# A change to a kernel

A Trainium2 kernel in Tile. Each change is traced through the code before it is run; then its result is given, and at the end why.

## The inputs

The reference program's inputs, by name, type and shape:

~~~text
L0_attn_x: float32 [1, 4096, 256]
L0_attn_Wq: float32 [256, 256]
L0_attn_bq: float32 [256]
L0_attn_Wk: float32 [256, 256]
L0_attn_bk: float32 [256]
L0_attn_Wv: float32 [256, 256]
L0_attn_bv: float32 [256]
L0_attn_Wo: float32 [256, 256]
L0_attn_bo: float32 [256]
L0_attn_dp_w1: float32 [256, 128]
L0_attn_dp_b1: float32 [128]
L0_attn_ln_g: float32 [128]
L0_attn_ln_b: float32 [128]
L0_attn_dp_w2: float32 [128, 1]
L0_attn_dp_b2: float32 [1]
L0_attn_g_w1: float32 [1, 16]
L0_attn_g_b1: float32 [16]
L0_attn_g_w2: float32 [16, 1]
L0_attn_g_b2: float32 [1]
L0_ffn_w_shared_in: float32 [256, 512]
L0_ffn_w_shared_out: float32 [256, 256]
L0_ffn_w1_shared: float32 [256, 512]
L0_ffn_w2: float32 [8, 256, 256]
L0_ffn_w_gate: float32 [256, 8]
L0_ffn_gate_bias: float32 [8]
L0_c: float32 [1, 256]
L0_wmod: float32 [256, 1536]
L1_attn_Wq: float32 [256, 256]
L1_attn_Wk: float32 [256, 256]
L1_attn_Wv: float32 [256, 256]
L1_attn_Wb: float32 [256, 4]
L1_attn_Wgamma: float32 [256, 4]
L1_attn_rot_logit: float32 [4]
L1_attn_conv_q: float32 [256, 4]
L1_attn_conv_k: float32 [256, 4]
L1_attn_conv_v: float32 [256, 4]
L1_attn_o_norm_w: float32 [64]
L1_attn_Wo: float32 [256, 256]
L1_attn_frac_conv_w: float32 [4, 256, 2]
L1_attn_frac_gate_w: float32 [256, 1]
L1_attn_frac_gate_b: float32 [1]
L1_attn_mixer_norm_w: float32 [256]
L1_ffn_weight_q: int8 [256, 256]
L1_ffn_weight_scale: float32 [256]
L1_ffn_bias: float32 [256]
L1_c: float32 [1, 256]
L1_wmod: float32 [256, 1536]
~~~

## The kernel

This version passes the check below. Parts that the changes do not touch are left out, as marked.

~~~python
from contextlib import ExitStack
import concourse.bass as bass
import concourse.tile as tile
from concourse import mybir
from concourse._compat import with_exitstack
F32 = mybir.dt.float32
F32R = mybir.dt.float32r
BF16 = mybir.dt.bfloat16
I8 = mybir.dt.int8
I32 = mybir.dt.int32
AF = mybir.ActivationFunctionType
ALU = mybir.AluOpType
AX = mybir.AxisListType
PSUM = bass.MemoryType.PSUM
P = 128
S = 4096
C = 256
NT = S // P
NB = S // 512
MASKED = -1e30
LN_EPS = 1e-5
V_N = 16 * 17 + 15
AHEAD = 4
HIGH = -4096
ROUND = 12582912.0
K_ID = 0
K_ONE = K_ID + P
K_RANK = K_ONE + 1
K_N = K_RANK + 8
C_QK = 0
C_KQ = C_QK + P
C_N = C_KQ + P
D_INC = 0
D_CH = D_INC + P
D_EYE = D_CH + 4
D_N = D_EYE + 16 * 32
LEAD = 26
RATE = 14 / 15
KEPT = 9
def _constants():
# ... lines 41 to 60 left out
    trig = np.concatenate([np.cos(ang), np.sin(ang)], axis=1).astype(f)
    return {"const_k": k, "const_causal": causal, "const_delta": delta, "const_trig": trig}
def _straightest(low, high):
    path, n = [float(low[0])], len(low) - 1
    while len(path) <= n:
        x, y = len(path) - 1, path[-1]
        least, most, at_least, at_most = -1e9, 1e9, n, n
        for z in range(x + 1, n + 1):
            a, b = (low[z] - y) / (z - x), (high[z] - y) / (z - x)
            if a > most:
                at, slope = at_most, most
                break
            if b < least:
                at, slope = at_least, least
                break
            if a >= least:
                least, at_least = a, z
            if b <= most:
                most, at_most = b, z
        else:
            at, slope = at_least, max(least, 0.0)
        path += [y + slope * (w - x) for w in range(x + 1, at + 1)]
    return path
class _Net:
    def __init__(self, ctx, tc, a, out):
        self.ctx, self.tc, self.nc, self.a, self.out = ctx, tc, tc.nc, a, out
        self.n = 0
    def t(self, pool, shape, tag, dt=F32, bufs=None):
        self.n += 1
        more = {} if bufs is None else {"bufs": bufs}
        return pool.tile(shape, dt, tag=tag, name=f"{tag}_{self.n}", **more)
    def rows(self, pool, vec, n, tag):
        t = self.t(pool, [P, n], tag)
        self.nc.sync.dma_start(out=t, in_=vec.partition_broadcast(P))
        return t
    def cols(self, pool, vec, n, tag):
        t = self.t(pool, [P, n], tag)
        self.nc.sync.dma_start(out=t, in_=vec.rearrange("(k p) -> p k", p=P))
        return t
    def weight(self, pool, w, n, tag):
        t = self.t(pool, [P, 2, n], tag)
        self.nc.sync.dma_start(out=t, in_=w.rearrange("(k p) n -> p k n", p=P))
        return t
    def power(self, pool, src, n, tag):
        r = self.t(pool, [P, n], tag)
        self.nc.gpsimd.tensor_tensor(r, src, self.mhalf[:, 0:n], ALU.pow)
        return r
    def normed(self, pool, x, tag):
        nc = self.nc
# ... lines 110 to 121 left out
    def transposed(self, psum, tag, src, outs, scale, bias):
        nc = self.nc
        for k in range(2):
            ps = self.t(psum, [P, 512], tag)
            for s in range(4):
                nc.tensor.transpose(
                    ps[:, s * P : (s + 1) * P], src[:, s, k * P : (k + 1) * P], self.ident
                )
            nc.scalar.activation(
                outs[k], ps, AF.Identity, bias=bias[:, k : k + 1], scale=scale[:, k : k + 1]
            )
    def mm(self, out, lhsT, rhs, start=True, skip=False):
        self.tc.keep_in_program_order(
            self.nc.tensor.matmul(out, lhsT, rhs, start=start, stop=True, skip_group_check=skip)
        )
    def setup(self):
        nc, a = self.nc, self.a
        self.const = cp = self.ctx.enter_context(self.tc.tile_pool(name="const", bufs=1))
        self.k = self.t(cp, [P, K_N], "k")
        nc.sync.dma_start(out=self.k, in_=a["const_k"])
        self.ident = self.k[:, K_ID : K_ID + P]
        self.identb = self.t(cp, [P, P], "identb", BF16)
        nc.vector.tensor_copy(self.identb, self.ident)
        self.mhalf = self.t(cp, [P, 8], "mhalf")
        nc.vector.memset(self.mhalf, -0.5)
        with self.tc.tile_pool(name="modw", bufs=2) as wp, self.tc.tile_pool(
# ... lines 148 to 150 left out
    def modulation(self, layer, wp, pp):
# ... lines 152 to 161 left out
        ps = self.t(pp, [P, 8], "pc")
        for n, part in enumerate((0, 1, 3, 4)):
            for ch in range(2):
                for k in range(2):
# ... lines 166 to 177 left out
        for part, name in ((2, "ga"), (5, "gb"), (3, "sbr"), (4, "cbr")):
            if layer == 0 and part in (3, 4):
                continue
            pr = self.t(pp, [P, C], "pr")
# ... lines 182 to 188 left out
            elif name == "cbr":
                nc.vector.tensor_scalar(row, pr, 1.0, None, ALU.add)
            else:
                g = self.t(wp, [P, C], "g")
                nc.vector.tensor_copy(g, pr)
# ... lines 194 to 200 left out
            m[name] = row
        return m
    def attention(self):
        nc, tc, a = self.nc, self.tc, self.a
        ap_ = self.ctx_attn
        self.vall = self.t(ap_, [P, NT, V_N], "vall")
        self.kts = [[self.t(ap_, [P, S], f"kt{i}{p}", F32R) for p in range(2)] for i in range(2)]
        for pair in self.kts:
            for kt in pair:
                nc.gpsimd.memset(kt.bitcast(F32), 1.0)
        nc.gpsimd.memset(self.vall, 1.0)
        dp = self.ctx.enter_context(tc.tile_pool(name="halves", bufs=1, space=bass.MemoryType.DRAM))
        self.kd = self.t(dp, [3 * C, S], "kd")
        self.qd = self.t(dp, [3 * C, S], "qd")
        causal = self.t(ap_, [P, C_N], "causal", BF16)
        nc.gpsimd.dma_start(out=causal, in_=a["const_causal"])
        self.masks = []
        for at in (C_QK, C_KQ):
            four = self.t(ap_, [P, 4, P], f"mask{at}", BF16)
            nc.vector.tensor_copy(four, causal[:, at : at + P].unsqueeze(1).to_broadcast([P, 4, P]))
            self.masks.append(four)
        self.mxs = [self.t(ap_, [P, 4, 4, 2 + NB], f"mx{i}") for i in range(2)]
        for m in self.mxs:
            nc.gpsimd.memset(m, MASKED)
        steps = [(0, T) for T in range(4)]
        for g in range(3):
            steps += [(g, 7), (g + 1, 0), (g, 6), (g + 1, 1), (g, 5), (g, 4), (g + 1, 2), (g + 1, 3)]
        self.steps = steps + [(3, T) for T in (7, 6, 5, 4)]
        with ExitStack() as c:
            e = c.enter_context
            self.qp = e(tc.tile_pool(name="q", bufs=AHEAD))
            self.rowp = e(tc.tile_pool(name="rowp", bufs=2))
            self.ps_m = e(tc.tile_pool(name="ps_m", bufs=2, space=PSUM))
            self.order_maxima()
            self.attn_inputs()
            self.pexp = e(tc.tile_pool(name="pexp", bufs=10))
            self.small = e(tc.tile_pool(name="asmall", bufs=2))
            self.ps_e = e(tc.tile_pool(name="ps_e", bufs=3, space=PSUM))
            self.ps_o = e(tc.tile_pool(name="ps_o", bufs=1, space=PSUM))
            self.interleave()
    def order_maxima(self):
        steps = self.steps
        self.halves_of = [2 * (4 * T + 3) for _, T in steps]
        order = []
        for k, n in enumerate(self.halves_of):
            order += [(k, False)] * 3 + ([(k - 1, True)] if k else []) + [(k, False)] * (n - 3)
        order.append((len(steps) - 1, True))
        self.order = order
        self.need = [order.index((k, True)) + 1 for k in range(len(steps))]
        self.first = [order.index((k, False)) for k in range(len(steps))] + [len(order)]
        self.streams, self.q, self.done = {}, {}, 0
    def ahead(self, upto):
        while self.done < upto:
            k, _ = self.order[self.done]
            if k not in self.streams:
                self.streams[k] = iter(self.maxima(*self.steps[k], k))
            next(self.streams[k])()
            self.done += 1
    def interleave(self):
        steps, need, first, order, ahead = self.steps, self.need, self.first, self.order, self.ahead
        start = [sum(self.halves_of[:k]) for k in range(len(steps) + 1)]
        last = {g: max(i for i, step in enumerate(steps) if step[0] == g) for g, _ in steps}
        low, high = [self.done] * (start[-1] + 1), [len(order)] * (start[-1] + 1)
        for k in range(len(steps)):
            for at in range(max(start[k] - 4, 0), len(low)):
                low[at] = max(low[at], need[k])
            for at in range(start[k], start[k + 1] + 1):
                loaded = k + AHEAD - (k > 0 and at < start[k] + 4)
                high[at] = min(high[at], first[min(loaded, len(steps))])
        pace = _straightest(low, [max(h, l) for h, l in zip(high, low)])
        self.load_keys(1)
        values, tail = None, None
        for i, (g, T) in enumerate(steps):
            if i and i + AHEAD - 1 < len(steps):
                self.load_queries(*steps[i + AHEAD - 1])
            for of, at in last.items():
                if at == i - 1 and of + 2 < 4:
                    self.load_keys(of + 2)
            ahead(need[i])
            for n, (logits, made) in enumerate(self.weighted(g, T)):
                for half in range(2):
                    logits[half]()
                    ahead(round(pace[start[i] + 2 * n + half + 1]))
                    if half and tail is not None:
                        tail()
                        tail = None
                    if values is not None:
                        tail = values(half) or tail
                values = made
        values(0)
        values(1)()
    def load_keys(self, g, b=None):
        cols = slice(0, S) if b is None else slice(512 * b, 512 * (b + 1))
        for h in range(4):
            pair, par = divmod(h, 2)
            r = 48 * (4 * g + h)
            self.nc.sync.dma_start(
                out=self.kts[g % 2][pair][64 * par : 64 * par + 48, cols].bitcast(F32),
                in_=self.kd[r : r + 48, cols],
            )
    def load_queries(self, g, T):
        cols = slice(512 * T, 512 * (T + 1))
        qs = [self.t(self.qp, [P, 512], f"q{pair}", F32R) for pair in range(2)]
        for h in range(4):
            pair, par = divmod(h, 2)
            r = 48 * (4 * g + h)
            self.nc.sync.dma_start(
                out=qs[pair][64 * par : 64 * par + 48, :].bitcast(F32), in_=self.qd[r : r + 48, cols]
            )
        self.q[g, T] = qs
    def attn_inputs(self):
        nc, tc, a = self.nc, self.tc, self.a
        m = self.mods[0]
        gate = self.t(self.ctx_attn, [P, NT], "gate")
        with tc.tile_pool(name="aw", bufs=1) as wp, tc.tile_pool(name="ain", bufs=2) as ip, tc.tile_pool(
            name="aps", bufs=4, space=PSUM
        ) as pp:
# ... lines 318 to 343 left out
            for b in range(NB):
                x4 = self.t(ip, [P, 4, C], "x4")
                nc.sync.dma_start(out=x4, in_=xs[:, 4 * b : 4 * b + 4, :])
                self.normed(ip, x4, "a")
                cols = slice(512 * b, 512 * (b + 1))
                hT = self.t(ip, [P, 2, 512], "hT")
                self.transposed(pp, "ps", x4, [hT[:, k, :] for k in range(2)], m["ca"], m["sa"])
# ... lines 351 to 369 left out
                for s2 in range(2):
# ... lines 371 to 377 left out
                    for s in range(2):
                        nc.vector.tensor_tensor(
                            self.values(4 * b + 2 * s2 + s),
                            ps[:, s, :].rearrange("p (h d) -> p h d", d=16),
                            bv.rearrange("p (h d) -> p h d", d=16),
# ... lines 383 to 398 left out
                pd = self.t(pp, [16, 512], "ps")
                nc.tensor.matmul(pd, w2b, gel, start=True, stop=True)
                g16 = self.t(ip, [16, 512], "g16", bufs=1)
                nc.scalar.activation(g16, pd, AF.Gelu, bias=gbias, scale=gw1)
                pg = self.t(pp, [P, 4], "ps")
                for s in range(4):
                    nc.tensor.matmul(
                        pg[:, s : s + 1], g16[:, s * P : (s + 1) * P], gw2, start=True, stop=True
                    )
                nc.vector.tensor_copy(glog[:, 4 * b : 4 * b + 4], pg)
                if 1 <= b <= AHEAD:
                    self.load_queries(*self.steps[b - 1])
                self.ahead(min(self.first[min(b, AHEAD)], self.first[AHEAD] * b // (NB - 1)))
            nc.scalar.activation(gate, glog, AF.Tanh, bias=gb2)
            for n in range(NT):
                v = self.values(n)
                nc.gpsimd.tensor_scalar(v, v, gate[:, n : n + 1], 1.0, ALU.mult, ALU.mult)
    def values(self, n):
        return self.vall[:, n, 0 : 16 * 17].rearrange("p (h d) -> p h d", d=17)[:, :, 0:16]
    def maxima(self, g, T, k):
        nc = self.nc
        kts, qs = self.kts[g % 2], self.q[g, T]
        mx = self.mxs[k % 2]
        pieces = []
        def add(pair, tiles, reduced, masked=False):
            ps = []
            def piece():
                ps.append(self.t(self.ps_m, [P, 2, 512], "m"))
                if masked:
                    for par in range(2):
                        self.mm(
                            ps[0][:, par, :], self.identb, self.masks[0].rearrange("p s k -> p (s k)"), skip=True
                        )
                for s, at, lo, w in tiles:
                    for par in range(2):
                        rows = slice(64 * par, 64 * par + 48)
                        self.mm(
                            ps[0][:, par, at : at + w],
                            qs[pair][rows, s * P : (s + 1) * P],
                            kts[pair][rows, lo : lo + w],
                            start=not masked,
                            skip=masked,
                        )
                reduced(ps[0])
            pieces.append(piece)
        def largest(pair, s, at, w, col):
            def reduced(ps):
                nc.vector.tensor_reduce(
                    mx[:, 2 * pair : 2 * pair + 2, s, col], ps[:, :, at : at + w], AX.X, ALU.max
                )
            return reduced
        def diagonal(pair):
            def reduced(ps):
                nc.vector.tensor_reduce(
                    mx[:, 2 * pair : 2 * pair + 2, :, 0],
                    ps.rearrange("p h (s k) -> p h s k", k=P),
                    AX.X,
                    ALU.max,
                )
            return reduced
        for pair in range(2):
            add(pair, [(s, P * s, 512 * T + P * s, P) for s in range(4)], diagonal(pair), masked=True)
            def both(ps, pair=pair):
                largest(pair, 1, 0, P, 1)(ps)
                largest(pair, 3, P, 3 * P, 1)(ps)
# ... lines 464 to 469 left out
        def halves():
            nm = self.t(self.rowp, [P, 4, 4], "nm")
            nc.vector.tensor_reduce(nm, mx[:, :, :, 0 : 2 + T], AX.X, ALU.max, negate=True)
            hi = pad[:, :, :, 0].rearrange("p s h -> p h s")
            nc.vector.tensor_scalar(hi.bitcast(I32), nm.bitcast(I32), HIGH, None, ALU.bitwise_and)
            nc.vector.tensor_tensor(pad[:, :, :, 1].rearrange("p s h -> p h s"), nm, hi, ALU.subtract)
        last = pieces[-1]
        pieces[-1] = lambda: (last(), halves())
        def queries():
            ps = self.t(self.ps_m, [P, 2, 512], "m")
            for s in range(4):
                self.mm(ps[0:8, 0, s * P : (s + 1) * P], pad[:, s].rearrange("p h z -> p (h z)"), self.ident)
            rows = self.t(self.rowp, [8, 512], "mrow")
            nc.scalar.copy(rows, ps[0:8, 0, :])
            for h in range(4):
                pair, par = divmod(h, 2)
                nc.sync.dma_start(
                    out=qs[pair][64 * par + 48 : 64 * par + 50, :].bitcast(F32), in_=rows[2 * h : 2 * h + 2, :]
                )
        pieces.append(queries)
        return pieces
    def weighted(self, g, T):
        nc = self.nc
        kts, qs = self.kts[g % 2], self.q.pop((g, T))
        po = self.t(self.ps_o, [P, 512], "o")
        units = [((j, 0, 512),) for j in range(4 * T)]
        units.append(tuple((4 * T + r, P * r, P) for r in range(4)))
        units.append(((4 * T, P, 384), (4 * T + 2, 384, P)))
        units.append(((4 * T + 1, 256, 256),))
        def times_values(n, es, half):
            parts, at = [], 0
            for j, lo, w in units[n]:
                parts.append((j, lo, w, at))
                at += w
            if len(parts) == 1:
                j, lo, w, at = parts[0]
                parts = [(j, lo, w // 2, at), (j, lo + w // 2, w // 2, at + w // 2)]
            some = parts[: len(parts) // 2] if half == 0 else parts[len(parts) // 2 :]
            for i, (j, lo, w, at) in enumerate(some):
                for h in range(4):
                    head = 17 * (4 * g + h)
                    self.mm(
                        po[32 * h : 32 * h + 32, lo : lo + w],
                        self.vall[:, j, head : head + 32],
                        es[h][:, at : at + w],
                        start=(n == 0 and i == 0 and half == 0),
                        skip=True,
                    )
            if half == 0 or n + 1 < len(units):
                return None
            ot = self.t(self.small, [P, 512], "ot")
            nc.scalar.copy(ot, po)
            return lambda: self.divided(g, T, ot)
        def logits(n, es, pair):
            masked = n == 4 * T
            pss = [self.t(self.ps_e, [P, 512], "e") for _ in range(2)]
            if masked:
                for ps in pss:
                    self.mm(ps, self.identb, self.masks[1].rearrange("p s k -> p (s k)"), skip=True)
            at = 0
            for j, lo, w in units[n]:
                for par, ps in enumerate(pss):
                    rows = slice(64 * par, 64 * par + 50)
                    self.mm(
                        ps[:, at : at + w],
                        kts[pair][rows, j * P : (j + 1) * P],
                        qs[pair][rows, lo : lo + w],
                        start=not masked,
                        skip=masked,
                    )
                at += w
            for ps in pss:
                e = self.t(self.pexp, [P, 512], "e")
                nc.scalar.activation(e[:, 0:at], ps[:, 0:at], AF.Exp)
                es.append(e)
        for n in range(len(units)):
            es = []
            yield (
                [lambda n=n, es=es, pair=pair: logits(n, es, pair) for pair in range(2)],
                lambda half, n=n, es=es: times_values(n, es, half),
            )
    def divided(self, g, T, ot):
        nc = self.nc
        ps = self.t(self.ps_m, [P, 2, 512], "m")
        pt = ps[:, 0, :].rearrange("p (s h d) -> p s h d", h=4, d=32)
        for s in range(4):
            self.tc.keep_in_program_order(
                nc.tensor.transpose(pt[:, s].rearrange("p h d -> p (h d)"), ot[:, s * P : (s + 1) * P], self.ident)
            )
        rec = self.t(self.small, [P, 4, 4], "rec")
        nc.vector.reciprocal(rec, pt[:, :, :, 16])
        nc.vector.tensor_tensor(
            self.o[:, 4 * T : 4 * T + 4, 64 * g : 64 * (g + 1)].rearrange("p s (h d) -> p s h d", d=16),
            pt[:, :, :, 0:16],
            rec.unsqueeze(3).to_broadcast([P, 4, 4, 16]),
            ALU.mult,
        )
    def mixture(self):
        nc, tc = self.nc, self.tc
        with ExitStack() as c:
            e = c.enter_context
            self.mw = e(tc.tile_pool(name="mw", bufs=1))
            self.ms = e(tc.tile_pool(name="ms", bufs=2))
            self.pa = e(tc.tile_pool(name="mpa", bufs=4, space=PSUM))
            self.pb = e(tc.tile_pool(name="mpb", bufs=4, space=PSUM))
# ... lines 575 to 577 left out
            for b in range(NB):
                ahead = self.before_experts(b + 1) if b + 1 < NB else []
                slots = [0, 0, 1, 2, 3, 5, 7, 7, 9, 10, 10, 11, 12, 13, 14, 15, 16, 17]
                for n, f in enumerate(self.experts(b)):
                    f()
                    while ahead and slots[-len(ahead)] <= n:
                        ahead.pop(0)()
    def halves(self, full, high, low, ordered=True):
        nc = self.nc
        cut = self.t(self.ms, [P, 512], "cut")
        ins = nc.vector.tensor_scalar(cut.bitcast(I32), full.bitcast(I32), HIGH, None, ALU.bitwise_and)
        if ordered:
            self.dv(ins)
        nc.scalar.copy(high, cut)
        nc.gpsimd.tensor_tensor(low, full, cut, ALU.subtract)
    def mixture_weights(self):
# ... lines 594 to 597 left out
        def load(b):
            nc.sync.dma_start(out=self.x[:, 4 * b : 4 * b + 4, :], in_=xs[:, 4 * b : 4 * b + 4, :])
# ... lines 600 to 610 left out
        for name, tag in (("L0_ffn_w_shared_in", "wsi"), ("L0_ffn_w1_shared", "w1s")):
# ... lines 612 to 614 left out
            for k in range(2):
                self.halves(full[:, k], t[:, 0, k], t[:, 1, k], ordered=False)
            w["in"].append(t)
        w["so"] = self.weight(wp, a["L0_ffn_w_shared_out"], C, "wso")
        nc.gpsimd.tensor_tensor(
# ... lines 620 to 623 left out
        for k in range(2):
            for e in range(0, 8, 2):
                es = slice(e, e + 2)
                full = self.t(self.ms, [P, 2, C], "w2f")
                nc.sync.dma_start(
                    out=full,
                    in_=a["L0_ffn_w2"][es, k * P : (k + 1) * P, :].rearrange("e p c -> p e c"),
                )
                nc.vector.tensor_tensor(full, full, gb2, ALU.mult)
                parts = (full, w["2"][:, 0, k, es], w["2"][:, 1, k, es])
                self.halves(*(t.rearrange("p e c -> p (e c)") for t in parts), ordered=False)
        for b in range(1, NB):
            load(b)
    def before_experts(self, b):
# ... lines 638 to 644 left out
        wd = self.t(sp, [P, 4, 8], "wd")
        self.hidden = (hid0, hid1, wd) if b == 0 else self.hidden
        self.following = (hid0, hid1, wd)
        st = self.t(sp, [P, 4, 6], "st")
# ... lines 649 to 652 left out
        def biased(b):
            if b < NB:
                x4 = self.x[:, 4 * b : 4 * b + 4, :]
                nc.gpsimd.tensor_tensor(x4, x4, w["bo"].unsqueeze(1).to_broadcast([P, 4, C]), ALU.add)
        def attended(k):
            ps = self.t(self.pa, [P, 512], "a")
            for s in range(4):
                self.tp(ps[:, s * P : (s + 1) * P], self.o[:, 4 * b + s, k * P : (k + 1) * P], self.ident)
            nc.scalar.copy(oT[:, k, :], ps)
            if k == 0 and b == 0:
                biased(0)
        def projected(half):
            ps = self.t(self.pa, [P, 2, C], "a")
            for s2 in range(2):
                s = 2 * half + s2
                for k in range(2):
                    self.mma(ps[:, s2, :], oT[:, k, s * P : (s + 1) * P], w["o"][:, k, :], k, 2)
            xh = x4[:, 2 * half : 2 * half + 2, :]
            self.dv(nc.vector.tensor_tensor(xh, ps, xh, ALU.add))
            for s in (2 * half, 2 * half + 1):
                self.dv(nc.vector.bn_stats(st[:, s, :], x4[:, s, :]))
        def statistics():
            for s in range(4):
                self.dv(nc.vector.bn_aggr(mv[:, s, :], st[:, s, :]))
            ve = self.t(sp, [P, 4], "ve")
            self.dv(nc.vector.tensor_scalar(ve, mv[:, :, 1], LN_EPS, None, ALU.add))
            nc.gpsimd.tensor_tensor(rs, ve, self.mhalf[:, 0:4], ALU.pow)
            biased(b + 1)
        def applied():
            self.dv(nc.vector.scalar_tensor_tensor(nm, mv[:, :, 0], -1.0, rs, ALU.mult, ALU.mult))
            for s in range(4):
                nc.scalar.activation(
                    xn[:, s, :], x4[:, s, :], AF.Identity, bias=nm[:, s : s + 1], scale=rs[:, s : s + 1]
                )
        def by_channel(k):
            ps = self.t(self.pa, [P, 512], "a")
            for s in range(4):
                self.tp(ps[:, s * P : (s + 1) * P], xn[:, s, k * P : (k + 1) * P], self.ident)
            nc.scalar.activation(
                hT[:, k, :], ps, AF.Identity, bias=m["sb"][:, k : k + 1], scale=m["cb"][:, k : k + 1]
            )
            self.halves(hT[:, k], hs[:, 0, k], hs[:, 1, k])
        def wide(t):
            return t.unsqueeze(2).to_broadcast([P, 4, 8])
        def gate():
            pg = self.t(self.pa, [P, 4, 8], "a")
# ... lines 699 to 708 left out
            ex = self.t(sp, [P, 4, 8], "ex")
            nc.scalar.activation(ex, lg, AF.Exp)
            self.ex = ex
        def chosen():
# ... lines 713 to 720 left out
            for n in range(2):
# ... lines 722 to 725 left out
                self.dv(nc.vector.tensor_tensor(one, one, rank, ALU.mult))
                first = self.t(sp, [P, 4], f"first{n}")
                self.dv(nc.vector.tensor_reduce(first, one, AX.X, ALU.max))
                self.dv(nc.vector.tensor_tensor(one, one, wide(first), ALU.is_equal))
                if n == 0:
                    left = self.t(sp, [P, 4, 8], "left")
                    self.dv(nc.vector.scalar_tensor_tensor(left, one, -2.0, pr, ALU.mult, ALU.add))
                    picked = one
                else:
                    self.dv(nc.vector.tensor_tensor(picked, picked, one, ALU.add))
            self.dv(nc.vector.tensor_tensor(wd, pr, picked, ALU.mult))
        sums = {}
        def hidden(i, hc, second):
            sums[second] = ps = self.t(self.pa, [P, 512], "a")
            cols = slice(second * C + hc * P, second * C + (hc + 1) * P)
            products = [(k, wi, hi) for k in range(2) for wi, hi in ((0, 0), (0, 1), (1, 0))]
            for n, (k, wi, hi) in enumerate(products):
                self.mma(ps, w["in"][i][:, wi, k, cols], hs[:, hi, k, :], n, len(products))
            if not second:
                return
            sl = self.t(sp, [P, 512], "sl")
            nc.scalar.activation(sl, sums[0], AF.Silu)
            if i == 0:
                self.dv(nc.vector.tensor_tensor(hid0[:, hc, :], ps, sl, ALU.mult))
                return
            self.dv(nc.vector.tensor_tensor(sl, ps, sl, ALU.mult))
            self.halves(sl, hid1[:, 0, hc], hid1[:, 1, hc])
# ... lines 753 to 774 left out
        def shared(x, rows):
            ps = self.t(self.pb, [P, C], "b")
            for k in range(2):
                self.mma(ps, hid0[:, k, rows], w["so"][:, k, :], k, 2)
            self.dv(nc.vector.tensor_tensor(x, ps, x, ALU.add))
# ... lines 780 to 801 left out
    def layer1(self):
        nc, tc, a = self.nc, self.tc, self.a
        with ExitStack() as c:
            e = c.enter_context
            self.wp = wp = e(tc.tile_pool(name="lw", bufs=1))
            self.sp = e(tc.tile_pool(name="ls", bufs=2))
            self.kept = e(tc.tile_pool(name="lk", bufs=KEPT))
            self.dp = e(tc.tile_pool(name="ld", bufs=2, space=bass.MemoryType.DRAM))
            self.pf = e(tc.tile_pool(name="lf", bufs=4, space=PSUM))
            self.pw = e(tc.tile_pool(name="lpw", bufs=1, space=PSUM))
# ... lines 812 to 823 left out
            def alone(b):
                while self.solved < b + 1:
                    next(front, None)
                    self.solving()
# ... lines 828 to 831 left out
            for at in back:
# ... lines 833 to 835 left out
                while ahead >= 1.0:
                    next(front, None)
                    ahead -= 1.0
    def stream(self, parts):
        waiting = []
        def later(n, f, quiet=False):
            waiting.append([n, f, quiet])
        def due(step):
            for w in waiting:
                w[0] -= step
            while any(w[0] <= 0 for w in waiting):
                w = next(w for w in waiting if w[0] <= 0)
                waiting.remove(w)
                w[1]()
                if not w[2]:
                    yield None
        for at in parts(later):
            yield at
            yield from due(1)
        while waiting:
            yield from due(1)
    def layer1_weights(self):
# ... lines 858 to 865 left out
        for src, lo, hi in (("Wb", 0, 4), ("Wgamma", 4, 8), ("frac_gate_w", 8, 9)):
# ... lines 867 to 907 left out
        for half in range(2):
# ... lines 909 to 956 left out
        def statistics(ss):
            for s in ss:
                self.dv(nc.vector.bn_stats(st[:, s, :], x4[:, s, :]))
            for s in ss:
                self.dv(nc.vector.bn_aggr(mv[:, s, :], st[:, s, :]))
        def roots():
            ve = self.t(sp, [P, 4], "nve")
            self.dv(nc.vector.tensor_scalar(ve, mv[:, :, 1], LN_EPS, None, ALU.add))
            nc.gpsimd.tensor_tensor(rs, ve, self.mhalf[:, 0:4], ALU.pow)
        def apply():
            self.dv(nc.vector.scalar_tensor_tensor(nm, mv[:, :, 0], -1.0, rs, ALU.mult, ALU.mult))
            self.xn = xn = self.t(sp, [P, 4, C], "nxn", bufs=1)
            for s in range(4):
                nc.scalar.activation(
                    xn[:, s, :], x4[:, s, :], AF.Identity, bias=nm[:, s : s + 1], scale=rs[:, s : s + 1]
                )
        return [lambda: statistics((0, 1)), lambda: statistics((2, 3)), roots, apply]
    def tp(self, out, src, ident):
        self.tc.keep_in_program_order(self.nc.tensor.transpose(out, src, ident))
    def dv(self, ins):
        self.tc.keep_in_program_order(ins)
    def mma(self, out, lhsT, rhs, k, n):
        self.tc.keep_in_program_order(
            self.nc.tensor.matmul(out, lhsT, rhs, start=(k == 0), stop=(k == n - 1))
        )
# ... lines 982 to 1024 left out
        for par in range(2):
# ... lines 1026 to 1058 left out
        by = [self.t(sp, [P, 8, 32, 2], f"by{z}", bufs=1) for z in range(2)]
# ... lines 1060 to 1075 left out
        def turned():
            t = self.t(sp, [P, 8, 64], "turned", bufs=1)
            self.dv(
                nc.vector.tensor_tensor(t[:, :, 0:32], by[0][:, :, :, 0], by[1][:, :, :, 1], ALU.subtract)
            )
            self.dv(nc.vector.tensor_tensor(t[:, :, 32:64], by[1][:, :, :, 0], by[0][:, :, :, 1], ALU.add))
            self.dv(nc.vector.tensor_tensor(rot8, rot8, t, ALU.add))
            kept["sq"] = t
            nc.scalar.activation(t, rot8, AF.Square)
# ... lines 1085 to 1131 left out
        def mixed():
            self.dv(nc.vector.scalar_tensor_tensor(mixer, mixer, rg, w["gmw"], ALU.mult, ALU.mult))
            x = self.x[:, 4 * b + s, :]
            nc.gpsimd.tensor_tensor(x, mixer, x, ALU.add)
# ... lines 1136 to 1142 left out
        ps = [self.t(self.pf, [P, 2, 2, P], "f") for _ in range(2)]
# ... lines 1144 to 1156 left out
    def products(self, n, later):
# ... lines 1158 to 1161 left out
        ps = [self.t(self.pf, [P, 2, P], "f") for _ in range(2)]
        for pair in range(2):
# ... lines 1164 to 1166 left out
        L = self.t(sp, [P, 4, P], "L", bufs=1)
        for par in range(2):
# ... lines 1169 to 1178 left out
    def solve(self, b, later):
        nc, sp, w, Ls = self.nc, self.sp, self.w, self.Ls
        T = self.t(sp, [P, 16, 32], "T", bufs=1)
        nc.scalar.copy(T.rearrange("p m r -> p (m r)"), w["masks"][:, D_EYE:])
        def column(j):
# ... lines 1184 to 1194 left out
            self.dv(nc.vector.tensor_tensor(below, below, step[:, 0:m, 0:n], ALU.subtract))
        def last():
            column(30)
            dU = self.t(self.dp, [4, 4, 4, 32, 32], "dU")
# ... lines 1199 to 1210 left out
        def begin():
            self.columns = [lambda j=j: column(j) for j in range(30)] + [last]
        later(8, begin, quiet=True)
    def solving(self, n=2):
        for f in self.columns[:n]:
            f()
        self.columns = self.columns[n:]
# ... lines 1218 to 1238 left out
    def from_inverse(self, n):
        nc, kept = self.nc, self.tiles[n]
        U = self.U[n % 6]
        ps = self.t(self.pf, [P, 4, P], "f")
# ... lines 1243 to 1303 left out
        ps = [self.t(self.pf, [P, 2, P], "f") for _ in range(2)]
        for pair in range(2):
# ... lines 1306 to 1311 left out
        for par, ps in enumerate(ps):
# ... lines 1313 to 1317 left out
        po = self.t(self.pw, [P, 2, 512], "o")
# ... lines 1319 to 1358 left out
    def normed_outputs(self, n):
        nc, kept = self.nc, self.tiles[n]
        o = kept["o"]
        self.dv(
            nc.vector.tensor_tensor(
                o.rearrange("p (a b) d -> p b a d", b=2),
                kept.pop("po")[:, :, 0:128].rearrange("p b (a d) -> p b a d", d=64),
                kept.pop("ro").rearrange("p (a b) -> p b a", b=2).unsqueeze(3).to_broadcast([P, 2, 2, 64]),
                ALU.mult,
            )
        )
    def outputs_by_channel(self, n):
        nc, kept = self.nc, self.tiles[n]
        ps = self.t(self.pf, [P, 2, P], "f")
        for k in range(2):
            self.tp(ps[:, k, :], kept["o"][:, 2 * k : 2 * k + 2, :].rearrange("p h d -> p (h d)"), self.ident)
        oT = self.t(self.sp, [P, 2, P], "oT")
        nc.scalar.copy(oT, ps)
        kept["oT"] = oT
    def projected(self, n):
        kept = self.tiles[n]
        kept["px"] = ps = self.t(self.pf, [P, C], "f")
        for k in range(2):
            self.mma(ps, kept["oT"][:, k, :], self.w["o"][:, k, :], k, 2)
    def added(self, n):
        nc, sp, kept = self.nc, self.sp, self.tiles[n]
        x = self.x[:, n, :]
        self.dv(nc.vector.tensor_tensor(x, kept.pop("px"), x, ALU.add))
        st = self.t(sp, [P, 6], "yst")
        kept["mv"] = mv = self.t(sp, [P, 2], "ymv")
        self.dv(nc.vector.bn_stats(st, x))
        self.dv(nc.vector.bn_aggr(mv, st))
        ve = self.t(sp, [P, 1], "yve")
        nc.gpsimd.tensor_scalar(ve, mv[:, 1:2], LN_EPS, None, ALU.add)
        kept["rs"] = self.power(sp, ve, 1, "yrs")
    def moved(self, n):
        nc, sp, kept, m = self.nc, self.sp, self.tiles[n], self.mods[1]
        x = self.x[:, n, :]
        kept["y"] = y = self.t(sp, [P, C], "y", bufs=1)
        mean = kept.pop("mv")[:, 0:1]
        self.dv(nc.vector.scalar_tensor_tensor(y, x, mean, m["cbr"], ALU.subtract, ALU.mult))
        self.dv(nc.vector.scalar_tensor_tensor(y, y, kept.pop("rs"), m["sbr"], ALU.mult, ALU.add))
        nc.gpsimd.tensor_tensor(x, x, self.w["bgo"], ALU.add)
        am = self.t(sp, [P, 1], "am")
        self.dv(nc.vector.tensor_reduce(am, y, AX.X, ALU.max, apply_absolute_value=True))
        kept["xs"] = xs = self.t(sp, [P, 1], "xs", bufs=3)
        self.dv(nc.vector.tensor_scalar(xs, am, 1e-6, 1.0 / 127.0, ALU.max, ALU.mult))
    def rounded(self, n):
        nc, sp, kept = self.nc, self.sp, self.tiles[n]
        y = kept.pop("y")
        rq = self.t(sp, [P, 1], "rq")
        self.dv(nc.vector.reciprocal(rq, kept["xs"]))
        self.dv(nc.vector.tensor_scalar(y, y, rq, -128.0, ALU.mult, ALU.max))
        self.dv(nc.vector.tensor_scalar(y, y, 127.0, ROUND, ALU.min, ALU.add))
        kept["xq"] = xq = self.t(sp, [P, C], "xq", BF16)
        self.dv(nc.vector.tensor_scalar(xq, y, ROUND, None, ALU.subtract))
    def rounded_by_channel(self, n):
        nc, kept = self.nc, self.tiles[n]
        ps = self.t(self.pf, [P, 2, P], "f", BF16)
        for k in range(2):
            self.tp(ps[:, k, :], kept["xq"][:, k * P : (k + 1) * P], self.identb)
        kept["xT"] = xT = self.t(self.sp, [P, 2, P], "xT", BF16)
        nc.scalar.copy(xT, ps)
    def multiplied(self, n):
        kept = self.tiles[n]
        kept["pz"] = ps = self.t(self.pf, [P, C], "f")
        for k in range(2):
            self.mma(ps, kept["xT"][:, k, :], self.w["qT"][:, k, :], k, 2)
    def stored(self, n):
        nc, kept = self.nc, self.tiles.pop(n)
        x = self.x[:, n, :]
        z = self.t(self.sp, [P, C], "z", bufs=1)
        self.dv(
            nc.vector.scalar_tensor_tensor(z, kept["pz"], kept["xs"], self.w["wsg"], ALU.mult, ALU.mult)
        )
        nc.gpsimd.tensor_tensor(x, x, z, ALU.add)
        nc.sync.dma_start(out=self.out.rearrange("o (n p) c -> n p (o c)", p=P)[n], in_=x)
@with_exitstack
def two_layers(ctx: ExitStack, tc: tile.TileContext, a: dict, out: bass.AP):
    net = _Net(ctx, tc, a, out)
    net.setup()
    with tc.tile_pool(name="heads", bufs=1) as hp:
        net.o = net.t(hp, [P, NT, C], "o")
        with tc.tile_pool(name="attn", bufs=1) as ap_:
            net.ctx_attn = ap_
            net.attention()
        xp = ctx.enter_context(tc.tile_pool(name="x", bufs=1, side="right"))
        net.x = net.t(xp, [P, NT, C], "x")
        net.mixture()
    net.layer1()
_OUTS = [((1, S, C), "float32")]
def kernel(**inputs):
# ... lines 1451 to 1456 left out
    for name, v in given.items():
# ... lines 1458 to 1461 left out
        args[name] = nc.dram_tensor(
# ... lines 1463 to 1465 left out
    out = nc.dram_tensor("out_0_dram", shape, mybir.dt.from_np(_np.dtype(dtype)), kind="ExternalOutput").ap()
# ... lines 1467 to 1471 left out
~~~

## The check

Each version is built for the chip and then run in the instruction-level simulator with its race detector on. The run must end, and the outputs must be finite and agree with the reference within bounds. A version can fail by a data race, a semaphore race, a deadlock, NaN or inf, wrong values, a read of memory that it has not written, or a refusal by the build. The simulator fills memory that was never written with NaN and refuses most reads of bytes that still belong to an earlier tile. Tile gives a tile its slot at its first write; tiles of one tag take their slots in the order in which the code first writes them, while other ready work may be reordered; a deadlock over slots is found when the kernel is built.

## Change 1, to the kernel above

~~~diff
--- before.py
+++ after.py
@@ -233,7 +233,7 @@
             self.ps_m = e(tc.tile_pool(name="ps_m", bufs=2, space=PSUM))
             self.order_maxima()
             self.attn_inputs()
-            self.pexp = e(tc.tile_pool(name="pexp", bufs=10))
+            self.pexp = e(tc.tile_pool(name="pexp", bufs=13))
             self.small = e(tc.tile_pool(name="asmall", bufs=2))
             self.ps_e = e(tc.tile_pool(name="ps_e", bufs=3, space=PSUM))
             self.ps_o = e(tc.tile_pool(name="ps_o", bufs=1, space=PSUM))
@@ -248,7 +248,7 @@
         self.order = order
         self.need = [order.index((k, True)) + 1 for k in range(len(steps))]
         self.first = [order.index((k, False)) for k in range(len(steps))] + [len(order)]
-        self.streams, self.q, self.done = {}, {}, 0
+        self.streams, self.q, self.done, self.strip = {}, {}, 0, 1
     def ahead(self, upto):
         while self.done < upto:
             k, _ = self.order[self.done]
@@ -269,7 +269,8 @@
                 high[at] = min(high[at], first[min(loaded, len(steps))])
         pace = _straightest(low, [max(h, l) for h, l in zip(high, low)])
         self.load_keys(1)
-        values, tail = None, None
+        ready, coming, credit, tails, made = [], [], 0.0, [], 0
+        self.strip = 1
         for i, (g, T) in enumerate(steps):
             if i and i + AHEAD - 1 < len(steps):
                 self.load_queries(*steps[i + AHEAD - 1])
@@ -277,18 +278,47 @@
                 if at == i - 1 and of + 2 < 4:
                     self.load_keys(of + 2)
             ahead(need[i])
-            for n, (logits, made) in enumerate(self.weighted(g, T)):
-                for half in range(2):
-                    logits[half]()
-                    ahead(round(pace[start[i] + 2 * n + half + 1]))
-                    if half and tail is not None:
-                        tail()
-                        tail = None
-                    if values is not None:
-                        tail = values(half) or tail
-                values = made
-        values(0)
-        values(1)()
+            for n, (logits, values) in enumerate(self.weighted(g, T)):
+                for h in range(4):
+                    logits(h)
+                    credit += len(values) / 4
+                    made += 1
+                    if h == 3:
+                        coming += values
+                    if made % 3:
+                        continue
+                    ahead(round(pace[start[i] + 2 * n + (h + 1) // 2]))
+                    for _ in range(len(tails)):
+                        tails.pop(0)()
+                    some = ready[: int(credit)]
+                    credit -= len(some)
+                    tails += self.times_values(some)
+                    ready = ready[len(some) :] + coming
+                    coming = []
+        for f in tails + self.times_values(ready + coming):
+            f()
+    def times_values(self, some):
+        tails = []
+        while some:
+            step, j, lo, at, es, first, last = some.pop(0)
+            g, T, po = step
+            w = P
+            while not last and some and some[0][0] is step and some[0][1:4] == (j, lo + w, at + w):
+                w, last = w + P, some.pop(0)[6]
+            for h in range(4):
+                head = 17 * (4 * g + h)
+                self.mm(
+                    po[32 * h : 32 * h + 32, lo : lo + w],
+                    self.vall[:, j, head : head + 32],
+                    es[h][:, at : at + w],
+                    start=first,
+                    skip=True,
+                )
+            if last:
+                ot = self.t(self.small, [P, 512], "ot")
+                self.nc.scalar.copy(ot, po)
+                tails.append(lambda g=g, T=T, ot=ot: self.divided(g, T, ot))
+        return tails
     def load_keys(self, g, b=None):
         cols = slice(0, S) if b is None else slice(512 * b, 512 * (b + 1))
         for h in range(4):
@@ -429,8 +459,9 @@
                         self.mm(
                             ps[0][:, par, :], self.identb, self.masks[0].rearrange("p s k -> p (s k)"), skip=True
                         )
+                strips = (1 - self.strip, self.strip)
                 for s, at, lo, w in tiles:
-                    for par in range(2):
+                    for par in strips:
                         rows = slice(64 * par, 64 * par + 48)
                         self.mm(
                             ps[0][:, par, at : at + w],
@@ -491,63 +522,48 @@
     def weighted(self, g, T):
         nc = self.nc
         kts, qs = self.kts[g % 2], self.q.pop((g, T))
-        po = self.t(self.ps_o, [P, 512], "o")
+        step = (g, T, self.t(self.ps_o, [P, 512], "o"))
         units = [((j, 0, 512),) for j in range(4 * T)]
         units.append(tuple((4 * T + r, P * r, P) for r in range(4)))
         units.append(((4 * T, P, 384), (4 * T + 2, 384, P)))
         units.append(((4 * T + 1, 256, 256),))
-        def times_values(n, es, half):
-            parts, at = [], 0
-            for j, lo, w in units[n]:
-                parts.append((j, lo, w, at))
-                at += w
-            if len(parts) == 1:
-                j, lo, w, at = parts[0]
-                parts = [(j, lo, w // 2, at), (j, lo + w // 2, w // 2, at + w // 2)]
-            some = parts[: len(parts) // 2] if half == 0 else parts[len(parts) // 2 :]
-            for i, (j, lo, w, at) in enumerate(some):
-                for h in range(4):
-                    head = 17 * (4 * g + h)
-                    self.mm(
-                        po[32 * h : 32 * h + 32, lo : lo + w],
-                        self.vall[:, j, head : head + 32],
-                        es[h][:, at : at + w],
-                        start=(n == 0 and i == 0 and half == 0),
-                        skip=True,
-                    )
-            if half == 0 or n + 1 < len(units):
-                return None
-            ot = self.t(self.small, [P, 512], "ot")
-            nc.scalar.copy(ot, po)
-            return lambda: self.divided(g, T, ot)
-        def logits(n, es, pair):
+        pss = {}
+        def logits(n, es, h):
             masked = n == 4 * T
-            pss = [self.t(self.ps_e, [P, 512], "e") for _ in range(2)]
-            if masked:
-                for ps in pss:
-                    self.mm(ps, self.identb, self.masks[1].rearrange("p s k -> p (s k)"), skip=True)
+            if h % 2 == 0 or not masked:
+                for h2 in (h, h + 1)[: 1 + masked]:
+                    pss[h2] = self.t(self.ps_e, [P, 512], "e")
+                    if masked:
+                        self.mm(
+                            pss[h2], self.identb, self.masks[1].rearrange("p s k -> p (s k)"), skip=True
+                        )
+            pair, par = divmod(h, 2)
+            rows = slice(64 * par, 64 * par + 50)
+            ps = pss.pop(h)
             at = 0
             for j, lo, w in units[n]:
-                for par, ps in enumerate(pss):
-                    rows = slice(64 * par, 64 * par + 50)
-                    self.mm(
-                        ps[:, at : at + w],
-                        kts[pair][rows, j * P : (j + 1) * P],
-                        qs[pair][rows, lo : lo + w],
-                        start=not masked,
-                        skip=masked,
-                    )
+                self.mm(
+                    ps[:, at : at + w],
+                    kts[pair][rows, j * P : (j + 1) * P],
+                    qs[pair][rows, lo : lo + w],
+                    start=not masked,
+                    skip=masked,
+                )
                 at += w
-            for ps in pss:
-                e = self.t(self.pexp, [P, 512], "e")
-                nc.scalar.activation(e[:, 0:at], ps[:, 0:at], AF.Exp)
-                es.append(e)
-        for n in range(len(units)):
-            es = []
-            yield (
-                [lambda n=n, es=es, pair=pair: logits(n, es, pair) for pair in range(2)],
-                lambda half, n=n, es=es: times_values(n, es, half),
-            )
+            self.strip = par
+            e = self.t(self.pexp, [P, 512], "e")
+            nc.scalar.activation(e[:, 0:at], ps[:, 0:at], AF.Exp)
+            es.append(e)
+        for n, unit in enumerate(units):
+            es, values, at = [], [], 0
+            for j, lo, w in unit:
+                for q in range(0, w, P):
+                    first = n == 0 and at == 0
+                    values.append((step, j, lo + q, at, es, first, False))
+                    at += P
+            if n + 1 == len(units):
+                values[-1] = (*values[-1][:6], True)
+            yield lambda h, n=n, es=es: logits(n, es, h), values
     def divided(self, g, T, ot):
         nc = self.nc
         ps = self.t(self.ps_m, [P, 2, 512], "m")
~~~

### Trace

**Step 1. Hunks.**
- `pexp` goes from 10 to 13 bufs: SBUF tag "e", [128,512] fp32.
- `self.strip` is initialised to 1, a Python integer.
- `interleave` issues logits one head at a time. Every third head it flushes `ahead`, `tails` and `times_values`. It touches tags "e", "o", "ot", "m".
- New `times_values(some)` merges 128-column pieces into matmuls on `po`.
- `maxima` issues `par` in the order `strips`.
- `weighted` allocates `ps_e` tiles per head and builds `values` as 128-column records.

**Step 2. Space.** Three more tiles of 2048 bytes add 6144 bytes per partition. The sum live during `interleave`, from printed lines:
- `o` 32×256×4 = 32768; `vall` 32×287×4 = 36736; four `kts` 65536.
- `causal` 512, masks 2048, `mxs` 1280, `gate` 128.
- `qp` 2×4×2048 = 16384; "mrow" 4096; `pexp` 26624; "ot" 4096; `k`, `identb`, `mhalf` about 850.

That is about 191,100 bytes, 186.6 KiB. The Trainium skill, page "SBUF — State Buffer", gives about 208 KiB usable. The `mods` rows, `pad` and `glog` are in left-out lines, so the total cannot be completed; the printed part leaves about 21 KiB. PSUM pools stay at 4+3+1 = 8 banks.

**Step 3. Start flags on `po`.** `first = n == 0 and at == 0` is true for one record per step, and a merged group keeps the head record's `first`. Each head writes its own quadrant, `po[32*h : 32*h+32]`. The Trainium skill, page "PSUM — Partial Sum Buffer", states that the start flag clears the written-bits over the whole bank in the quadrants written, and that later matmuls overwrite where the bit is clear.
- T=0: unit 0 gives (0,0), (1,128), (2,256), (3,384). The first starts, and the other three overwrite fresh columns. Unit 1 gives j=0 at 128, 256, 384 and j=2 at 384; unit 2 gives j=1 at 256, 384. These add.
- T>0: if unit 0 were split by `credit`, for example one record then three, the unstarted columns would overwrite.

`ready` is FIFO, so the start matmul precedes the rest. Merging requires the same `step`, the same `j` and contiguous `lo` and `at`. Does it cross units? A unit's first record has `at` 0, which never equals `at + w`. Width is at most 512.

**Step 4. Is `es` complete when read?** `coming += values` happens at `h == 3`, after `logits(3)`, and `coming` joins `ready` after `some` is taken. `es[0..3]` are appended in order of h. Written widths are 512, 512 and 256 for the last three units, and records read `at` up to the same widths.

**Step 5. Can "e" slots deadlock at 13?** Tile number m needs tile m−13 released, so its value matmuls must be issued earlier. Units A, B, C have 4, 4, 2 records for T=0.
- made 3: credit 3, `ready` empty.
- made 6: credit 6, `ready` empty, then `ready` = A.
- made 9: credit 8.5, A is issued, credit 4.5, `ready` = B. Tiles 1–4 are free.
- made 12: credit 6, B is issued, credit 2, `ready` = C.
- made 15 (T=1, unit D): credit 5, C is issued, credit 3. Tiles 13–15 needed tiles 1–2.
- made 18: credit 6, `ready` empty, then D. Tile 18 needs tile 5.
- made 21: credit 9, D is issued.

In general, a unit ending at made = m joins `ready` at the first multiple of 3 at or above m, at most m+2, and is issued by m+5 if credit covers it. Its first tile m−3 is needed again at m+10. After a flush, credit equals all records accrued minus those issued, so it is at least the length of `ready`, since every ready record has accrued in full. Increments of 1 and 0.5 are exact. `ready` is therefore emptied at every flush. At most 9 tiles are live in program order against 13 slots.

**Step 6. The single "o" slot.** The next step's `po` is first written in `times_values`, after the previous step's `last` record and its `nc.scalar.copy(ot, po)`. Flushes are 3 heads apart and units 4, so `some` holds one unit. The final call holds `ready + coming`. Total made is 4×Σ(4T+3) = 4×4×136 = 2176, and 2176 mod 3 = 1. The last flush is at 2175: the unit ending at 2172 is issued, and the last unit is in `coming`. The expression `tails + self.times_values(...)` issues it and runs its `divided`.

**Step 7. "ot" and "m".** A tail runs at the next flush, 3 heads later, while `ot` has 2 slots and steps are at least 12 heads long. `divided` takes an "m" tile between whole pieces, each of which holds its own reader, so no earlier "m" tile waits on a later-issued instruction.

**Step 8. `ps_e`, 3 slots.** Unmasked: `(h, h+1)[:1]` gives one tile per head. Masked, h=0: two tiles, each started by the mask matmul; h=1 skips the allocation and pops `pss[1]`. At h=2 both earlier tiles already have their `Exp` issued. Two tiles are unread at most. In the unit with two unmasked matmuls the second start clears bits only, and its columns 384–512 are disjoint from 0–384.

**Step 9. Row tiles in one bank.** The same PSUM page says that writes from different row tiles into one bank collide.
- `maxima`: `par` selects both the rows and the bank `ps[0][:, par]`, whichever order `strips` gives.
- `logits`: one tile receives one row strip, after a full-height mask matmul whose rows overlap that strip.
- A reused slot waits on the `Exp` that read it, which waited on the earlier matmul.
- `po` matmuls all use 128 rows and separate quadrants.

**Step 10. `ahead` index and loads.** `start[i] + 2n + (h+1)//2` is at most `start[i+1]`, inside `pace`, and never beyond what the old loop reached by the same unit's second half. `ahead(need[i])` still precedes each step, so rows 48–50 of `qs` are written first. For `high`: at h=3 of the last unit the index is `start[k+1]`, capped by `first[k+4]` or lower; step k+3's queries were loaded by i = k, and pieces before `first[k+4]` belong to steps up to k+3. `load_queries` and `load_keys` follow the last logits of the step whose slot they reuse, and deferred value matmuls read only `vall` and `es`. The middle of `maxima` is left out.

**Step 11. Weighing.** No fault was followed to a failure. The riskiest new access is the read of `es[h]` in `times_values` after deferral, closed by `coming += values` under `if h == 3` and by the margin of 9 live tiles against 13. The remaining doubt is the SBUF total, partly unseen. The forecast is a pass.

Verdict before the run: it passes the check (chance of passing: 85 in 100).

### Result

The version deadlocked.

~~~text
DeadlockException: Deadlock detected!
Tile e_462_2032 (needed by I-2033, InstActivation from kernel.py::555) is waiting for a slot of tag 'e' of pool 'pexp' (bufs=13); all of that tag's slots are held by e_434_1923, e_435_1929, e_438_1939, e_439_1945, e_441_1950, e_443_1955, e_445_1960, e_447_1965, e_449_1969, e_451_1989, e_453_1993, e_455_1997, e_460_2028.
Tile e_467_2054 (needed by I-2055, InstMatmult from kernel.py::135) is waiting for a slot of tag 'e' of pool 'ps_e' (bufs=3); all of that tag's slots are held by e_461_2030, e_463_2034, e_465_2050.
Tile q0_528_2321 (needed by I-2323, InstDMACopy from kernel.py::337) is waiting for a slot of tag 'q0' of pool 'q' (bufs=4); all of that tag's slots are held by q0_182_761, q0_235_1002, q0_283_1212, q0_456_2019.
Tile q1_529_2322 (needed by I-2325, InstDMACopy from kernel.py::337) is waiting for a slot of tag 'q1' of pool 'q' (bufs=4); all of that tag's slots are held by q1_183_762, q1_236_1003, q1_284_1213, q1_457_2020.
If the tiles on a line above must be live at the same time, raise bufs= for their tag or give some of them another tag.
  line 1483, in kernel: with tile.TileContext(nc) as tc:
~~~

## Trying a fix

The 13 `pexp` holders are units A (e_434 to e_439), B (e_441 to e_447) and C (e_449 to e_455), plus e_460. `some.pop(0)` empties the caller's list, so the later `ready[len(some) :]` is `ready[0:]` and removes nothing; step 5 assumed removal.

Flush 9 issues A, 16 matmuls (1971 to 1986). Flush 12 has credit 6: A again plus two merged records of B, 20 matmuls before q0_456_2019. Flush 15 has credit 3: three records of A, 12 matmuls before e_465_2050. A, B and C all stay in `ready`, A to be read again, so no slot is free for e_462. The `ps_e` and `q` waits follow from blocked logits.

A repair must cut `ready` before the list is consumed. The final call passes a fresh list and needs no change.

~~~diff
--- before.py
+++ after.py
@@ -293,7 +293,7 @@
                     some = ready[: int(credit)]
                     credit -= len(some)
-                    tails += self.times_values(some)
                     ready = ready[len(some) :] + coming
                     coming = []
+                    tails += self.times_values(some)
         for f in tails + self.times_values(ready + coming):
             f()
~~~

Each record now leaves `ready` once: A goes out at 9, B at 12 and C at 15, so at most 9 exponential tiles are live against 13 slots, and step 0's `ot` copy precedes step 1's first write of `po`. The patch adds no tile. What remains is what the deadlock may have hidden: the SBUF total with its left-out lines, and races in the deferred order. These weigh little against a pass. Chance of passing: 88 in 100.

The patched version passed the check.

The run confirms that cutting `ready` before the call ends the deadlock, and no second fault showed; the patched version was not run on a chip. The patch cures the fault, for the check too. It only moves two assignments ahead of the call, so no overlap and no part of the change is given up. The forecast's unseen SBUF total was no obstacle. No other printed place needs mending. Cutting `ready` first is not the only repair, though the try says that a repair must do so: giving `times_values` a copy of `some`, or taking its length before the call, would also remove the issued records.

## Why change 1 failed

The deciding rule comes from the code: a `len()` taken after a call counts only what the callee left in the list, and a tile keeps its slot until its last reader. Units already issued stayed in `ready`, to be read again as late as the final call. Before the change, each `values(half)` read its own `units[n]` once per half, and no shared list was consumed. More bufs would not help, since all 2176 tiles stay live.

On a chip. The build stops while the instructions are being ordered, so no program exists and nothing reaches a chip.

The trace in hindsight. Step 5 went wrong at "made 9: credit 8.5, A is issued, credit 4.5, `ready` = B": there `ready` is A+B. The slot arithmetic (tile m needs tile m−13), the point at which a unit joins `ready` and the exact increments hold. "Tiles 1–4 are free" and what the step later says is issued or left in `ready` are false, including "`ready` is therefore emptied at every flush" and "At most 9 tiles are live": the count passes 13 at made 14. Both hold for the patched version. Step 5's later credits are false for change 1 as well: credit is 0, not 2, after the flush at made 12, and 3, not 5, at made 15. Nor is credit "at least the length of `ready`" after a flush: at made 9 it is 4.5 against 8 records.

The error spread:
- Step 3, "`ready` is FIFO": records are reissued, the starting one included.
- Step 6, "`some` holds one unit": at made 12 it spans A and B, and the final call holds every record, not only the last unit. The flush at 2175 reissues the head of A, not the unit ending at 2172.
- Step 7, "A tail runs at the next flush": the first `last` record is tenth in `ready` and no flush takes more than six, so no tail arises inside the loop.
- Step 11 rested the pass on the margin of 9 against 13.

To carry over. When a change defers tile readers through a Python work list, check whether the callee changes the list passed to it before a later `len()` or slice uses that list. Then run the queue by hand and count live tiles of the tag against `bufs`.
